# A change to a kernel

A Trainium2 kernel in raw Bass. Each change is traced through the code before it is run; then its result is given, and at the end why.

## The inputs

From the reference program:

~~~python
kernel_name = 'mk_gnn_resnorm_d2_gnn_r8_96c75d'
~~~

The reference program's inputs, by name, type and shape:

~~~text
x: float32 [12500, 64]
src: int32 [412500]
dst: int32 [412500]
edge_attr_2: float32 [412500, 2]
edge_attr_64: float32 [412500, 64]
L1_gnn_flux_Wh: float32 [3, 64, 64]
L1_gnn_flux_bh: float32 [3, 64]
L1_gnn_flux_Wo: float32 [64, 128]
L1_gnn_flux_bo: float32 [128]
L1_gnn_flux_ln_w: float32 [128]
L1_gnn_flux_ln_b: float32 [128]
L1_gnn_a_Wh: float32 [3, 64, 64]
L1_gnn_a_bh: float32 [3, 64]
L1_gnn_a_Wo: float32 [64, 64]
L1_gnn_a_bo: float32 [64]
L1_gnn_a_ln_w: float32 [64]
L1_gnn_a_ln_b: float32 [64]
~~~

## The kernel

This version passes the check below. Parts that the changes do not touch are left out, as marked.

~~~python
from contextlib import ExitStack, contextmanager
import concourse.bass as bass
import concourse.mybir as mybir
F32 = mybir.dt.float32
BF16 = mybir.dt.bfloat16
I32 = mybir.dt.int32
U8 = mybir.dt.uint8
FP8 = mybir.dt.float8e4
ALU = mybir.AluOpType
ACT = mybir.ActivationFunctionType
AX = mybir.AxisListType.X
P = 128
N = 12500
E = 412500
C = 64
K = 16
NB = 4
CH = -(-E // (P * K))
T = CH * K
EP = P * T
J = -(-N // P)
NP = P * J
# ... lines 23 to 29 stand in the diff
MANY = 4
PAIRS = J // 2
GN = 8
# ... lines 33 to 41 left out
N_LAST = N - (J - 1) * P
W4 = 2 * C + 2
ROW = 5 * C
JG = 14
NG = J // JG
GP = 8
PADP = max(p for p in range(1, P + 1) if 2 * (EP - E) % p == 0)
EPS = 1e-5
PAD_DST = 128 * P - 1
HE = 1024
TL = HE // P
HS = -(-E // HE)
SUB = HE // 2
SUBS = 2 * HS
ER = 4 * HE
RR = -(-E // ER)
# ... lines 58 to 67 left out
PARTS = GC // GB
BLKS = HQ * PARTS
RN = 4
# ... lines 71 to 77 stand in the diff
DONE = (HS - RB - (HS - RB) % RB - DONE_LAG * RB) // RB
DONE_PEEL = RB + (HS - RB) % RB + DONE_LAG * RB
HG = JG // 2
BLK2 = BLK + SLOTS + 8
J0 = 2 * DONE
JL = J - J0
assert 0 < DONE < PAIRS - 1 and JL > 1 and HS - RB > DONE_PEEL
CLEARS = 101
LONE_AT = (HS - 1) % RB
LONE_FIRST = LONE_AT + RB
LONES = (HS - LONE_FIRST + RB - 1) // RB
# ... lines 89 to 113 left out
def chunks(eng, body, total=CH, ring=NB, more=0):
# ... lines 115 to 132 left out
    def sem(name):
        held.append(nc.alloc_semaphore(name))
        return held[-1]
# ... lines 136 to 138 left out
class Chain:
    def __init__(self, eng, sem):
        self.eng, self.sem, self.base, self.n = eng, sem, 0, 0
    def link(self, ins):
        self.n += 1
        ins.then_inc(self.sem, 1)
        self.eng.wait_ge(self.sem, self.base + self.n)
    def at(self, base):
        self.base, self.n = base, 0
def build_program(nc, x, src, dst, nvec, fWh, fbh, fWo, fbo, flw, flb, aWh, abh, aWo, abo, alw, alb, out):
    scratch = lambda name, shape, dt=F32: nc.dram_tensor(name, shape, dt).ap()
    X = scratch("x_layer", (NP, C))
    XP = scratch("x_parts", (P, J * 3 * C), BF16)
    X1 = scratch("x_mid", (NP, C))
    S = scratch("running", (EP, C))
# ... lines 154 to 161 left out
    SRC2 = scratch("src_split", (EP, 2), BF16)
# ... lines 163 to 165 left out
    NEAR16 = scratch("near_ids", (RR * ER,), BF16)
# ... lines 167 to 171 left out
    with top:
        sb = lambda name, shape, dt=F32: top.enter_context(nc.sbuf_tensor(name, shape, dt))
# ... lines 174 to 186 left out
        picked = held.enter_context(nc.sbuf_tensor("picked", [P, PICKS, 2, SLOTS, 2], BF16))
        with ExitStack() as ctx:
# ... lines 189 to 195 left out
            src_in, dst_written = early_sem("early_src_in"), early_sem("early_dst_written")
# ... lines 197 to 200 left out
        with nc.If(general == 0):
            nc.all_engine_barrier()
            with semaphores(nc) as ahead_sem, nc.sbuf_tensor("edge_et", [P, RB, 4, TL], F32) as et:
                et_in = [ahead_sem(f"edge_et_in{b}") for b in range(2)]
                with ExitStack() as ctx:
                    x_parts = [ctx.enter_context(nc.sbuf_tensor(f"x_parts{i}", [P, J, 3 * C], BF16)) for i in range(2)]
# ... lines 207 to 243 left out
def prepare(nc, src, dst, DST, wide_src, dst_f, src_in, dst_written, ident, eps_col, ones, node_ramp, rises, row_key):
    with semaphores(nc) as sem_, ExitStack() as ctx:
        sem = lambda name: sem_(f"prep_{name}")
        sb = lambda name, shape, dt=F32: ctx.enter_context(nc.sbuf_tensor(f"prep_{name}", shape, dt))
        dst_i = sb("dst_i", [P, T], I32)
        firsts = sb("firsts", [P, NBLK])
        rise = sb("rise", [P, P])
        rises_ps = ctx.enter_context(nc.psum_tensor("rises_ps", [P, NBLK], F32))
        padded, src_padded, loaded, consts, order, pool_order = (
            sem(n) for n in ("padded", "src_padded", "loaded", "consts", "order", "pool_order"))
        firsts_ready, rises_seen, tables = (sem(n) for n in ("firsts_ready", "rises_seen", "tables"))
        mid = slice(NEAR, NEAR + T)
        block = ctx.enter_context(nc.Block())
        def bring_in(eng, own, e, signal, padded, count):
# ... lines 258 to 264 stand in the diff
            bring_in(sp, dst_i, dst, loaded, padded, 1)
            sp.wait_ge(tables, 1)
            sp.dma_start(DST[0:EP].rearrange("(p t) -> p t", p=P), dst_f).then_inc(dst_written, 16)
# ... lines 268 to 274 stand in the diff
                act.dma_start(wide_src[r.start + 1:r.stop + 1, 0:NEAR], rows[r, :]).then_inc(src_in, 16)
        @block.gpsimd
        def _(pool):
            o = Chain(pool, pool_order)
            o.link(pool.memset(rise[:, :], 0.0))
            o.link(pool.affine_select(out=rise[:, :], in_=rise[:, :], compare_op=ALU.not_equal, fill=1.0,
                                      base=0, pattern=[[-1, P]], channel_multiplier=1))
            pool.affine_select(out=rise[:, :], in_=rise[:, :], compare_op=ALU.not_equal, fill=-1.0,
                               base=1, pattern=[[-1, P]], channel_multiplier=1).then_inc(consts, 1)
# ... lines 284 to 291 left out
            pool.affine_select(out=ident[:, :], in_=ident[:, :], compare_op=ALU.not_equal, fill=1.0,
                               base=0, pattern=[[-1, P]], channel_multiplier=1).then_inc(consts, 1)
# ... lines 294 to 299 left out
        def _(dve):
            o = Chain(dve, order)
# ... lines 302 to 308 stand in the diff
            dve.memset(rises[:, NBLK:NBLK + 1], 1.0)
            for g in range(NG):
                dve.tensor_scalar(row_key[:, g:g + 1], dst_f[:, 0:1], -float(g * JG * P), None, ALU.add).then_inc(order, 1)
            o.n += NG
            dve.wait_ge(order, o.n)
            o.link(dve.memset(row_key[0:1, :], -float(NP)))
            dve.wait_ge(rises_seen, 1)
            o.link(dve.tensor_copy(rises[:, 0:NBLK], rises_ps[:, :]))
def prepare_general(nc, src, dst, nvec, NV, B, src_sb, keep, ident, ones, first_dst, lead_idx, goes_on, passes, ends_here):
    with semaphores(nc) as sem_, ExitStack() as ctx:
        sem = lambda name: sem_(f"all_{name}")
        sb = lambda name, shape, dt=F32: ctx.enter_context(nc.sbuf_tensor(f"all_{name}", shape, dt))
# ... lines 321 to 329 left out
        cleared, zeroed, loaded, listed, order, diag_ready, rows_seen, nv_done, b_zero = (
            sem(n) for n in ("cleared", "zeroed", "loaded", "listed", "order", "diag_ready", "rows_seen", "nv_done", "b_zero"))
        block = ctx.enter_context(nc.Block())
        @block.sync
        def _(sp):
            sp.wait_ge(cleared, 2)
            for own, e in ((dst_i[:, :], dst), (src_sb[:, :], src)):
                sp.dma_start(own[0:P - 1, :], e[0:(P - 1) * T].rearrange("(p t) -> p t", p=P - 1)).then_inc(loaded, 16)
                sp.dma_start(own[P - 1:P, 0:E_LAST], e[(P - 1) * T:E].rearrange("(p t) -> p t", p=1)).then_inc(loaded, 16)
# ... lines 339 to 351 left out
        def _(pool):
            pool.memset(zeros[:, :], 0.0).then_inc(zeroed, 1)
            pool.iota(part_row[:, :], pattern=[[1, 1]], base=0, channel_multiplier=T,
                      allow_small_or_imprecise_dtypes=True).then_inc(listed, 1)
# ... lines 356 to 360 left out
        def _(dve):
            o = Chain(dve, order)
            dve.memset(dst_i[:, :], PAD_DST).then_inc(cleared, 1)
# ... lines 364 to 368 left out
            dve.wait_ge(loaded, 64)
            o.link(dve.tensor_copy(dst_f[:, :], dst_i[:, :]))
            dve.tensor_scalar(diag[:, 0:P], ident[:, :], dst_f[:, 0:1], None, ALU.mult).then_inc(diag_ready, 1)
            dve.tensor_scalar(diag[:, P:2 * P], ident[:, :], dst_f[:, T - 1:T], None, ALU.mult).then_inc(diag_ready, 1)
# ... lines 373 to 376 left out
            dve.wait_ge(listed, 1)
# ... lines 378 to 386 left out
def find_nodes(nc, x, src, dst, nvec, XP, DST, SRC2, ET, NEAR16, BASE, BASE_F, work_buf, nv_buf, wide_src, src_in, dst_written,
               src_f, node_ramp, rises, row_key, ident, ones, cnt, has, rcnt, end_idx, start_idx, beyond, src_at, near_at, slot_at, picked):
    with semaphores(nc) as sem_, ExitStack() as ctx:
        sem = lambda name: sem_(f"find_{name}")
        sb = lambda name, shape, dt=F32: ctx.enter_context(nc.sbuf_tensor(f"find_{name}", shape, dt))
        node_id, start, at = sb("node_id", [P, J]), sb("start", [P, J + 1]), sb("at", [P, PAIRS])
# ... lines 393 to 397 left out
        hit = [sb(f"hit{i}", [P, HG, n]) for i, n in enumerate((BLK, BLK2))]
# ... lines 399 to 404 left out
        first_at, span_gap, past = sb("first_at", [1, 2 * HQ], I32), sb("span_gap", [1, 2 * HQ]), sb("past", [P, 1])
        tile_low = sb("tile_low", [P, 2 * HQ])
# ... lines 407 to 419 stand in the diff
        split, low, mid = same2[:, :].rearrange("p (t c) -> p t c", c=2), src_f[:, NEAR:NEAR + T].bitcast(I32), slice(NEAR, NEAR + T)
        end_ps, any_ps = (ctx.enter_context(nc.psum_tensor(n, [P, J], F32)) for n in ("end_ps", "any_ps"))
        banks = [ctx.enter_context(nc.psum_tensor(f"bank{i}", [P, 512], F32)) for i in range(6)]
        edge_ps = [b[:, 0:4 * RR].rearrange("p (t r) -> p t r", t=4) for b in banks[2:4]]
# ... lines 424 to 438 stand in the diff
        lanes_ready, placed = sem("lanes_ready"), sem("placed")
# ... lines 440 to 445 stand in the diff
            o = Chain(pool, pool_order)
            pool.iota(node_id[:, :], pattern=[[P, J]], base=0, channel_multiplier=1,
                      allow_small_or_imprecise_dtypes=True).then_inc(consts, 1)
            pool.iota(even_id[:, :], pattern=[[2 * P, PAIRS]], base=0, channel_multiplier=2,
                      allow_small_or_imprecise_dtypes=True).then_inc(consts, 1)
            pool.iota(odd_id[:, :], pattern=[[2 * P, PAIRS]], base=1, channel_multiplier=2,
                      allow_small_or_imprecise_dtypes=True).then_inc(consts, 1)
            pool.iota(done_by[:, :], pattern=[[RB * HE, DONE]], base=(DONE_PEEL - STORE_LAG) * HE, channel_multiplier=0,
# ... lines 454 to 458 left out
            pool.affine_select(out=down[:, :], in_=down[:, :], compare_op=ALU.not_equal, fill=1.0,
                               base=-1, pattern=[[-1, P]], channel_multiplier=1).then_inc(consts, 1)
            pool.memset(wrap[0:1, P - 1:P], 1.0).then_inc(consts, 1)
            o.link(pool.memset(place_of[:, :, :, :], 0.0))
            for k in range(2):
                for i in range(2):
                    pool.affine_select(out=place_of[:, k, i, :], in_=place_of[:, k, i, :], compare_op=ALU.not_equal, fill=1.0,
                                       base=k * P - i, pattern=[[1, P]], channel_multiplier=-2).then_inc(consts, 1)
            pool.wait_ge(dst_written, 32)
            for g in range(NG):
                pool.wait_ge(found, g + 1)
# ... lines 470 to 475 stand in the diff
                for i in range(2):
# ... lines 477 to 482 stand in the diff
            pe.wait_ge(consts, 11)
            for g in range(NG):
# ... lines 485 to 491 left out
            for k in range(NG):
                pe.wait_ge(lanes_ready, k + 1)
                for half in range(2):
                    for i in range(2):
                        mm = pe.matmul(start_ps[:, half, :], place_of[:, half, i, :], lane_start[:, i, k * HG:(k + 1) * HG],
                                       start=(i == 0), stop=(i == 1))
# ... lines 498 to 504 stand in the diff
                    turn = 8 * k + g
                    if turn >= 2:
                        pe.wait_ge(e_taken, turn - 1)
                    for t in range(4):
                        cols = slice((4 * u + t) * P, (4 * u + t + 1) * P)
                        of = e_src_f[:, cols] if f == 0 else e_near[:, cols] if f == 1 else e_nv[:, k % 2, cols, f - 2]
                        mm = pe.transpose(edge_ps[turn % 2][:, t, :], of, ident[0:RR, 0:RR])
                    mm.then_inc(e_turned, 1)
# ... lines 513 to 516 left out
            pe.matmul(any_ps[:, 0:1], ones[:, :], big[:, :], start=True, stop=True).then_inc(told, 1)
        @block.scalar
        def _(act):
# ... lines 520 to 526 stand in the diff
                    act.dma_start(to[0:96, :], rows[0:96, cols]).then_inc(e_in[b], 16)
                    act.dma_start(to[96:RR - 1, :], rows[96:RR - 1, cols]).then_inc(e_in[b], 16)
                    if over(k):
                        act.dma_start(to[RR - 1:RR, 0:over(k)], e[(RR - 1) * ER + k * HE:(RR - 1) * ER + k * HE + over(k)]
                                      .rearrange("(r t) -> r t", r=1)).then_inc(e_in[b], 16)
                rows = nvec[0:(RR - 1) * ER, :].rearrange("(r t) d -> r t d", t=ER)
                act.dma_start(e_nv[0:96, b, :, :], rows[0:96, cols, :]).then_inc(e_in[b], 16)
                act.dma_start(e_nv[96:RR - 1, b, :, :], rows[96:RR - 1, cols, :]).then_inc(e_in[b], 16)
                if over(k):
                    act.dma_start(e_nv[RR - 1:RR, b, 0:over(k), :], nvec[(RR - 1) * ER + k * HE:(RR - 1) * ER + k * HE + over(k), :]
                                  .rearrange("(r t) d -> r t d", r=1)).then_inc(e_in[b], 16)
            act.wait_ge(after_clear, 1)
# ... lines 539 to 548 stand in the diff
                    f, u = g // 2, g % 2
                    turn = 8 * k + g
                    act.wait_ge(e_turned, turn + 1)
                    to = work[:, b, :, f * TL + 4 * u:f * TL + 4 * u + 4]
                    if f == 0:
                        to = to.bitcast(I32)
                    act.activation(to, edge_ps[turn % 2][:, :, :].rearrange("p t r -> p r t"), ACT.Copy).then_inc(e_taken, 1)
                act.wait_ge(e_taken, 8 * k + 8)
# ... lines 557 to 565 stand in the diff
            act.wait_ge(e_based, 32)
            act.wait_ge(e_near_out, 16 * 8)
            act.wait_ge(e_stored, 16 * 4)
# ... lines 569 to 593 stand in the diff
            sp.wait_ge(spans, 1)
            for t in range(2 * HQ):
                at_edge = sp.value_load(first_at[0:1, t:t + 1], min_val=0, max_val=E - SPAN)
# ... lines 597 to 599 left out
        def _(dve):
            o = Chain(dve, order)
            dve.wait_ge(consts, 11)
# ... lines 603 to 623 stand in the diff
                o.link(dve.tensor_scalar(low, wide_src[:, mid], 7, None, ALU.logical_shift_right))
                o.link(dve.tensor_copy(split[:, :, 1], low))
# ... lines 626 to 657 stand in the diff
                if d == 1:
                    dve.wait_ge(src_out, 16)
                into = same_sum if d == 1 else same
                o.link(dve.tensor_tensor(into, src_f[:, NEAR:NEAR + T], src_f[:, NEAR - d:NEAR - d + T], ALU.is_equal))
                if d > 1:
                    o.link(dve.tensor_tensor(same_sum, same_sum, same, ALU.add))
            def gaps():
                dve.wait_ge(e_after, 32)
                oe.link(dve.tensor_tensor(gap[:, 0:7], base[:, 1:8], base[:, 0:7], ALU.subtract))
# ... lines 667 to 671 left out
                dve.sem_inc(e_tables, 1)
# ... lines 673 to 675 left out
            for g in range(NG):
# ... lines 677 to 680 left out
                for b, tiles in enumerate(in_bank):
                    own, n = slice(tiles[0], tiles[-1] + 1), len(tiles)
                    lanes = slice(g * HG + tiles[0], g * HG + tiles[-1] + 1)
                    o.link(dve.tensor_tensor(less[:, own, :], rows_of(g, b)[:, :, 0:NBLK], even_id[:, lanes].unsqueeze(2).broadcast_to([P, n, NBLK]), ALU.is_lt))
                    o.link(dve.tensor_scalar(at[:, lanes], rows_of(g, b)[:, :, NBLK], -1.0, float(T), ALU.add, ALU.mult))
                dve.sem_inc(row_used, 1)
                o.link(dve.tensor_reduce(t[:, js], less[:, :, :], AX, ALU.add))
# ... lines 688 to 695 stand in the diff
                dve.wait_ge(fetched[g], 16 * HG)
                for i, (ids, n) in enumerate(((even_id, BLK), (odd_id, BLK2))):
                    o.link(dve.tensor_tensor(hit[i][:, :, :], near[:, lanes, 0:n], ids[:, lanes].unsqueeze(2).broadcast_to([P, HG, n]), ALU.is_lt))
                    o.link(dve.tensor_reduce(t[:, lanes], hit[i][:, :, :], AX, ALU.add))
# ... lines 700 to 702 left out
                o.link(dve.tensor_copy(start[:, js].rearrange("p (m k) -> p k m", k=2), start_ps))
                o.link(dve.tensor_copy(slot_at[:, js], start[:, js]))
                if g == 1:
# ... lines 706 to 718 stand in the diff
            o.link(dve.tensor_scalar(span_high, ids, 7, None, ALU.logical_shift_right))
            o.link(dve.tensor_scalar(span_base, ids, float(J), None, ALU.mult))
            o.link(dve.scalar_tensor_tensor(ids, span_high, -float(P * J - 1), span_base, ALU.mult, ALU.add))
            o.link(dve.tensor_copy(span_base, span_dst))
            o.link(dve.tensor_tensor(near_at[:, :, :].rearrange("p k (i c) -> p k i c", i=2),
                                     span_base.rearrange("p (k i c) -> p k i c", i=2, c=GC),
                                     tile_low[:, :].rearrange("p (k i) -> p k i", i=2).unsqueeze(3).broadcast_to([P, HQ, 2, GC]), ALU.subtract))
# ... lines 726 to 741 left out
            dve.tensor_tensor(big[:, :], big[:, :], most[:, :], ALU.add).then_inc(asked, 1)
# ... lines 743 to 755 left out
def gather_rows(pool, XP, src_at, rows, used, fetched, before, ahead=None):
# ... lines 757 to 768 left out
def first_layer(nc, SRC2, A, XP, XP2, parts, rcnt, cnt, ident, src_at, near_at, slot_at, picked, values, win):
    now, new = parts
    with semaphores(nc) as sem_, ExitStack() as ctx:
        sem = lambda name: sem_(f"one_{name}")
        sb = lambda name, shape, dt=F32: ctx.enter_context(nc.sbuf_tensor(f"one_{name}", shape, dt))
        value = sb("value", [P, 2 * J])
        slot = sb("slot", [P, 2, 2, P], BF16)
        slot_id, mask, high_base = sb("slot_id", [P, SLOTS]), sb("mask", [P, 2, SLOTS], BF16), sb("high_base", [P, 1])
# ... lines 777 to 780 left out
        xp = sb("xp", [P, 2, 3, C], BF16)
        rows = sb("rows", [P, 2, 2 * GB, 3 * C], BF16)
# ... lines 783 to 789 left out
        listed, hot_ready, counted, taken, issued, storing = (
            sem(n) for n in ("listed", "hot_ready", "counted", "taken", "issued", "storing"))
        summed, made, order, values_set = (sem(n) for n in ("summed", "made", "order", "values_set"))
        sel_ready, used, edge_made, edge_order, tabled = (sem(n) for n in ("sel_ready", "used", "edge_made", "edge_order", "tabled"))
        x_in = [sem(f"x_in{g}") for g in range(NG)]
# ... lines 795 to 797 left out
        def _(pool):
            pool.iota(value[:, :], pattern=[[1, 2 * J]], base=0, channel_multiplier=0,
                      allow_small_or_imprecise_dtypes=True).then_inc(listed, 1)
            pool.iota(slot_id[:, :], pattern=[[1, SLOTS]], base=0, channel_multiplier=0,
                      allow_small_or_imprecise_dtypes=True).then_inc(listed, 1)
# ... lines 803 to 841 left out
        def _(dve):
            o = Chain(dve, order)
            oe = Chain(dve, edge_order)
            om = Chain(dve, mask_order)
            dve.wait_ge(listed, 2)
# ... lines 847 to 867 left out
            def trim(h):
                om.at(h.c)
                own = picked[:, h.place % PICKS, :, :, 0]
# ... lines 871 to 874 left out
                dve.scalar_tensor_tensor(own, own, 1.0, mask[:, :, :], ALU.add, ALU.mult).then_inc(masked, 1)
# ... lines 876 to 901 left out
        def _(pe):
# ... lines 903 to 915 left out
            def step(h, more=True):
                for s in range(QUADS):
# ... lines 918 to 931 left out
                    if s == 2:
                        if early(h, 2):
                            for g in range(NG):
                                pe.wait_ge(x_in[g], 16)
# ... lines 936 to 953 left out
        def _(act):
            for g in range(NG):
                cols = slice(g * JG * 3 * C, (g + 1) * JG * 3 * C)
                act.dma_start(now[:, g * JG:(g + 1) * JG, :].rearrange("p j c -> p (j c)"), XP[:, cols]).then_inc(x_in[g], 16)
            def list_slots(h):
# ... lines 959 to 963 left out
                act.activation(slot[:, h.b, 1, :], turned_ps[:, 1, :], ACT.Identity, bias=high_base[:, 0:1]).then_inc(slots_ready, 1)
            def step(h, more=True):
# ... lines 966 to 968 left out
                for s in range(QUADS):
# ... lines 970 to 972 left out
                    act.activation(to, count[s % 2][:, :, 0:4 * J].rearrange("p b (n v) -> p v b n", n=2),
                                   ACT.Copy, saturate=True).then_inc(taken, 1)
# ... lines 975 to 993 left out
        i, at = (m * 2 * GB + e) // GC, (m * 2 * GB + e) % GC
# ... lines 995 to 997 left out
def split3(o, dve, whole, parts, rest):
    o.link(dve.tensor_copy(parts[0], whole))
    o.link(dve.tensor_tensor(rest, whole, parts[0], ALU.subtract))
    o.link(dve.tensor_copy(parts[1], rest))
    o.link(dve.tensor_tensor(rest, rest, parts[1], ALU.subtract))
    o.link(dve.tensor_copy(parts[2], rest))
# ... lines 1004 to 1010 left out
        self.at = 2 * (h.fifth - 1) if edge else 2 * h.c + 2 * HQ
# ... lines 1012 to 1020 left out
def later_layers(nc, A, XP2, XP3, parts, rcnt, src_at, near_at, values, win, x, T5, X1, Y3, eps_col, ident,
                 fWh, fbh, fWo, fbo, flw, flb, aWh, alw, alb, ET, et, et_in):
    with semaphores(nc) as sem_, ExitStack() as ctx:
        sem = lambda name: sem_(f"two_{name}")
        sb = lambda name, shape, dt=F32: ctx.enter_context(nc.sbuf_tensor(f"two_{name}", shape, dt))
        xw, rest = sb("xw", [P, 2, C]), sb("rest", [P, 2, C])
        xp = sb("xp", [P, 2, 3, C], BF16)
        rows = sb("rows", [P, PARTS, 2 * GB, 3 * C], BF16)
# ... lines 1029 to 1054 left out
        cleared, loaded, setup = sem("cleared"), sem("loaded"), sem("setup")
        names = "squares rooted normed turned x_ready h_ready m_ready y_ready y_done o_ready o_used sq_ready var2 std_ready row_done y3_done"
        sems = {k: sem(k) for k in names.split()}
        row_stored = [sem(f"row_stored{b}") for b in range(RN)]
        x_in = [sem(f"x_in{b}") for b in range(RN)]
# ... lines 1060 to 1067 left out
        def _(act):
            def set_up():
                act.wait_ge(cleared, 3)
                for half in range(2):
                    r = slice(C * half, C * half + C)
                    for i in range(3):
                        act.dma_start(W[r, i, r], fWh[i, :, :]).then_inc(loaded, 16)
                        act.dma_start(bh[r, i:i + 1], fbh[i, :].rearrange("(c o) -> c o", o=1)).then_inc(loaded, 16)
                    act.dma_start(WY[r, r], aWh[0, :, :]).then_inc(loaded, 16)
                    act.dma_start(wo[r, :], fWo).then_inc(loaded, 16)
                for t, a in ((bo, fbo), (flw_b, flw), (flb_b, flb), (alw_b, alw), (alb_b, alb)):
                    act.dma_start(t[:, :], a.partition_broadcast(P)).then_inc(loaded, 16)
# ... lines 1080 to 1091 left out
            def flux_root(n):
                act.wait_ge(sems["var2"], n + 1)
                act.activation(ssq[:, :], ssq[:, :], ACT.Sqrt, bias=eps_col[:, 0:1], scale=1.0 / (2 * C)).then_inc(sems["std_ready"], 1)
            def node(it, final=False):
# ... lines 1096 to 1098 left out
                act.activation(stat[:, :], stat[:, :], ACT.Sqrt, bias=eps_col[:, 0:1], scale=1.0 / C).then_inc(sems["rooted"], 1)
# ... lines 1100 to 1104 left out
                act.activation(xT[:, :], tp, ACT.Copy).then_inc(sems["x_ready"], 1)
# ... lines 1106 to 1118 left out
        def _(sp):
            def load(h, layer):
                b = (h.b2 + layer) % 2
                if not layer and early(h, 2):
                    return
                sp.wait_ge(summed, layer * DP + h.c - 1)
                sp.dma_start(win[:, b, :, :, :].rearrange("p h j n -> p (h j n)"), A[bass.ds(pair_of(h, layer) * P, P), :]).then_inc(brought[b], 16)
# ... lines 1126 to 1163 left out
        def _(pe):
# ... lines 1165 to 1169 left out
            def first(it):
# ... lines 1171 to 1187 left out
            def step(h, layer, ending=False):
# ... lines 1189 to 1201 left out
                for at in range(2 * J):
                    half, j = at // J, at % J
# ... lines 1204 to 1222 left out
        def _(dve):
            o = Chain(dve, order)
            oe = Chain(dve, edge_order)
# ... lines 1226 to 1271 left out
            base = oi.n
# ... lines 1273 to 1276 left out
            def flux_in(m, slot, turn, full):
# ... lines 1278 to 1285 left out
                part = [y3[:, slot, :, i, :] for i in range(3)]
# ... lines 1287 to 1310 left out
            def norm(it, sums, done, final=False):
                if not final:
                    oi.at(base + it.n * LINKS - (LINKS - FIRST_LINKS) if from_item(it, 1) else base)
                own = xn[:, it.slot, :, :]
# ... lines 1315 to 1363 left out
def bring(nc, X, x3):
    with semaphores(nc) as sem, nc.Block() as block:
        loaded = sem("x3_loaded")
# ... lines 1367 to 1372 left out
        sem = lambda name: sem_(f"{tag}_{name}")
        sb = lambda name, shape, dt=F32: ctx.enter_context(nc.sbuf_tensor(f"{tag}_{name}", shape, dt))
        rows = sb("rows", [P, NB, K, C])
# ... lines 1376 to 1436 left out
    sem = lambda name: sem_(f"{tag}_m_{name}")
    sb = lambda name, shape, dt=F32: ctx.enter_context(nc.sbuf_tensor(f"{tag}_m_{name}", shape, dt))
# ... lines 1439 to 1466 left out
        pool.indirect_dma_start(S, bass.IndirectOffsetOnAxis(ap=lead_idx[:, 0:1], axis=0), carried[:, 0:width], None,
                                compute_op=ALU.add).then_inc(mended, 16)
# ... lines 1469 to 1472 left out
        sem = lambda name: sem_(f"{tag}_{name}")
        sb = lambda name, shape, dt=F32: ctx.enter_context(nc.sbuf_tensor(f"{tag}_{name}", shape, dt))
# ... lines 1475 to 1533 left out
def edge_pass(nc, src, LONE, T5, X1, Y3, ET, et, et_in, NEAR16, BASE, BASE_F, ACC, ident, eps_col, aWh, abh, aWo, abo, cnt, alw, alb, out):
# ... lines 1535 to 1537 left out
    with semaphores(nc) as sem_, ExitStack() as ctx:
        sem = lambda name: sem_(f"edge_{name}")
        sb = lambda name, shape, dt=F32: ctx.enter_context(nc.sbuf_tensor(f"edge_{name}", shape, dt))
        ps = lambda name, shape: ctx.enter_context(nc.psum_tensor(f"edge_{name}", shape, F32))
        rows = sb("rows", [P, RB, TL, W5])
# ... lines 1543 to 1574 left out
        node_sums, own = sb("node_sums", [P, 2, SC]), sb("own", [P, 2, W5])
# ... lines 1576 to 1584 left out
        sums_ps, part, kept = ps("sums_ps", [P, 512]), ps("part", [P, TL, C]), ps("kept", [P, 512])
# ... lines 1586 to 1616 left out
        def store(eng, h, u, at=None):
# ... lines 1618 to 1627 left out
        def _(sp):
            L = sems["loaded"]
            sp.dma_start(base_i[:, :], BASE.rearrange("(o s) -> o s", o=1)[:, 0:SUBS + 2]).then_inc(sems["base_in"], 16)
            first = src[LONE_FIRST * HE:(LONE_FIRST + (LONES - 1) * RB) * HE].rearrange("(k t) -> k t", t=RB * HE)[:, 0:P]
# ... lines 1632 to 1653 left out
            bases = []
# ... lines 1655 to 1925 left out
        def _(dve):
# ... lines 1927 to 1950 left out
            dve.wait_ge(sems["loaded"], n_loaded)
# ... lines 1952 to 1971 left out
            base = o.n
# ... lines 1973 to 2086 left out
            oe = Chain(dve, sems["order_e"])
# ... lines 2088 to 2106 left out
def node_mlps(nc, x, x3, X1, T4, B, start_idx, eps_col, ident, fWh, fbh, fWo, fbo, flw, flb, aWh, alw, alb):
    PAD_J = -(-J // GP) * GP
    NGP = PAD_J // GP
    with semaphores(nc) as sem_, ExitStack() as ctx:
        sem = lambda name: sem_(f"mlp_{name}")
        sb = lambda name, shape, dt=F32: ctx.enter_context(nc.sbuf_tensor(f"mlp_{name}", shape, dt))
        ps = lambda name, shape: ctx.enter_context(nc.psum_tensor(f"mlp_{name}", shape, F32))
# ... lines 2114 to 2141 left out
        real = [min(GP, J - g * GP) for g in range(NGP)]
        @block.sync
        def _(sp):
            L = sems["loaded"]
# ... lines 2146 to 2178 left out
            dve.wait_ge(sems["loaded"], n_loaded)
# ... lines 2180 to 2291 left out
def flux_pass(nc, T4, B, NV, S4, src_sb, keep, first_dst, run_end, ident, eps_col, aWh, abh, aWo, abo):
    Q = K // 2
    H = K * C // 512
    with semaphores(nc) as sem_, ExitStack() as ctx:
        sem = lambda name: sem_(f"flux_{name}")
        sb = lambda name, shape, dt=F32: ctx.enter_context(nc.sbuf_tensor(f"flux_{name}", shape, dt))
        ps = lambda name, shape: ctx.enter_context(nc.psum_tensor(f"flux_{name}", shape, F32))
        rows = sb("rows", [P, NB, K, ROW])
# ... lines 2300 to 2339 left out
            L = sems["loaded"]
# ... lines 2341 to 2471 left out
        def _(dve):
# ... lines 2473 to 2478 left out
            dve.wait_ge(sems["loaded"], n_loaded)
# ... lines 2480 to 2488 left out
            base = o.n
# ... lines 2490 to 2512 left out
            def combine(h):
# ... lines 2514 to 2539 left out
                first = run[:, h.b2, :, 0]
# ... lines 2541 to 2554 left out
def final(nc, S4, T4, X1, out, run_end, carried, ident, goes_on, passes, ends_here, lead_idx, end_idx,
          has, cnt, eps_col, alw, alb):
    with semaphores(nc) as sem_, ExitStack() as ctx:
        sem = lambda name: sem_(f"fin_{name}")
        sb = lambda name, shape, dt=F32: ctx.enter_context(nc.sbuf_tensor(f"fin_{name}", shape, dt))
        sums = sb("sums", [P, 2, JG, W4])
        own = sb("own", [P, 2, JG, 2 * C])
# ... lines 2562 to 2567 left out
        mended, order, loaded, squares, rooted, used, done, stored = (
# ... lines 2569 to 2653 left out
~~~

## The check

Each version is built for the chip and then run in the instruction-level simulator with its race detector on. The run must end, and the outputs must be finite and agree with the reference within bounds. A version can fail by a data race, a semaphore race, a deadlock, NaN or inf, wrong values, a read of memory that it has not written, or a refusal by the build. The simulator fills memory that was never written with NaN and refuses most reads of bytes that still belong to an earlier tile.

## Change 1, to the kernel above

~~~diff
--- before.py
+++ after.py
@@ -23,7 +23,9 @@
 SLOTS = 64
 BLK = 32
 NBLK = T // BLK
-NEAR = 7
+NEAR = 5
+XR = 4
+STRETCH = 101
 PICKS = 5
 PICKED = 3
 TB = 512 // (NBLK + 1)
@@ -71,7 +73,7 @@
 X_Y, X_F0, X_N, X_F1, X_W, X_B = 0, C, 2 * C, 2 * C + 2, 3 * C + 2, 4 * C + 2
 S_W, S_U, S_N = 0, C, 2 * C
 assert SUBS + 2 <= RR * ER // SUB and RR < P and RR > 96 and NP >= N + NW
-assert J % JG == 0 and CH > NB and P == 128 and J < P and T % BLK == 0 and 2 * SLOTS == P and JG % 2 == 0
+assert J % JG == 0 and CH > NB and P == 128 and J < P and T % BLK == 0 and T % STRETCH == 0 and STRETCH >= SLOTS and 2 * SLOTS == P and JG % 2 == 0
 assert GC % GB == 0 and BLKS == DP - 1 and DP % 2 == 1 and BLKS % 2 == 0 and PARTS == 5
 DONE_LAG = 3
 STORE_LAG = 12
@@ -258,7 +260,8 @@
             rows = e[0:(P - 1) * T].rearrange("(p t) -> p t", p=P - 1)
             eng.dma_start(own[0:96, :], rows[0:96, :]).then_inc(signal, 16)
             eng.wait_ge(padded, count)
-            eng.dma_start(own[96:P - 1, :], rows[96:P - 1, :]).then_inc(signal, 16)
+            eng.dma_start(own[96:112, :], rows[96:112, :]).then_inc(signal, 16)
+            eng.dma_start(own[112:P - 1, :], rows[112:P - 1, :]).then_inc(signal, 16)
             eng.dma_start(own[P - 1:P, 0:E_LAST], e[(P - 1) * T:E].rearrange("(p t) -> p t", p=1)).then_inc(signal, 16)
         @block.sync
         def _(sp):
@@ -268,7 +271,7 @@
             sp.dma_start(DST[EP:EP + BLK2].rearrange("(p t) -> p t", p=1), dst_f[P - 1:P, E_LAST:E_LAST + BLK2]).then_inc(dst_written, 16)
         @block.scalar
         def _(act):
-            act.wait_ge(loaded, 48)
+            act.wait_ge(loaded, 64)
             bring_in(act, wide_src[:, mid], src, src_in, src_padded, 2)
             rows = src[0:(P - 1) * T].rearrange("(p t) -> p t", p=P - 1)[:, T - NEAR:T]
             for r in (slice(0, 112), slice(112, P - 1)):
@@ -302,7 +305,7 @@
             dve.memset(dst_i[96:P, E_LAST:T], PAD_DST).then_inc(padded, 1)
             dve.memset(wide_src[0:1, 0:NEAR], -1).then_inc(src_padded, 1)
             dve.memset(eps_col[:, :], EPS)
-            dve.wait_ge(loaded, 48)
+            dve.wait_ge(loaded, 64)
             dve.tensor_copy(dst_f, dst_i[:, :]).then_inc(tables, 1)
             dve.wait_ge(tables, 1)
             dve.tensor_copy(firsts[:, :], dst_f.rearrange("p (b e) -> p b e", e=BLK)[:, :, 0]).then_inc(firsts_ready, 1)
@@ -407,13 +410,14 @@
         done_by, late = sb("done_by", [1, DONE]), flat[0:1, 4 * 2 * HQ * GC:4 * 2 * HQ * GC + DONE]
         e_dst, e_src = sb("e_dst", [RR, 2, HE], I32), sb("e_src", [RR, 2, HE], I32)
         e_nv = nv_buf[0:RR, :].rearrange("r (b e d) -> r b e d", b=2, d=2)
-        e_dst_f, e_src_f, e_near, e_near16 = sb("e_dst_f", [RR, HE]), sb("e_src_f", [RR, HE]), sb("e_near", [RR, HE]), sb("e_near16", [RR, HE], BF16)
+        e_src_f, e_near, e_near16 = sb("e_src_f", [RR, HE]), sb("e_near", [RR, HE]), sb("e_near16", [RR, HE], BF16)
+        base_below = sb("base_below", [RR, 8])
         base, base_i, after, gap = sb("base", [RR, 8]), sb("base_i", [RR, 8], I32), sb("after", [RR, 2], I32), sb("gap", [RR, 8])
         wide = sb("wide", [P, 1])
-        hits, most, t, u, end = sb("hits", [P, NBLK]), sb("most", [P, 1]), sb("t", [P, J]), sb("u", [P, J]), sb("end", [P, J])
+        hits, most, t, u, end = sb("hits", [P, T // STRETCH]), sb("most", [P, 1]), sb("t", [P, J]), sb("u", [P, J]), sb("end", [P, J])
         big = sb("big", [P, 1])
         real = sb("real", [P, 1])
-        x0 = sb("x0", [P, 2, JG, C])
+        x0 = sb("x0", [P, XR, JG, C])
         xp = sb("xp", [P, 2, JG, 3 * C], BF16)
         same2 = sb("same2", [P, 2 * T], BF16)
         same, same_sum = same2[:, 0:T], same2[:, T:2 * T]
@@ -424,15 +428,16 @@
         start_ps = banks[5][:, 0:JG].rearrange("p (k m) -> p k m", k=2)
         in_bank = [range(k, min(k + TB, HG)) for k in range(0, HG, TB)]
         rows_of = lambda g, b: banks[g % 2 * 3 + b][:, 0:TB * (NBLK + 1)].rearrange("p (j c) -> p j c", j=TB)[:, 0:len(in_bank[b]), :]
-        e_order, e_clear, e_ready, e_turned, e_taken, e_stored, e_near_out, e_based, e_tables, e_after, after_clear = (
-            sem(n) for n in ("e_order", "e_clear", "e_ready", "e_turned", "e_taken", "e_stored", "e_near_out", "e_based",
+        e_order, e_clear, e_turned, e_taken, e_stored, e_near_out, e_based, e_tables, e_after, after_clear = (
+            sem(n) for n in ("e_order", "e_clear", "e_turned", "e_taken", "e_stored", "e_near_out", "e_based",
                              "e_tables", "e_after", "after_clear"))
         e_in = [sem(f"e_in{b}") for b in range(2)]
         consts, order, pool_order, starts, ends, asked, told, slots_in, slots_listed = (
             sem(n) for n in ("consts", "order", "pool_order", "starts", "ends", "asked", "told", "slots_in", "slots_listed"))
-        x_in, x_out = ([sem(f"{n}{b}") for b in range(2)] for n in ("x_in", "x_out"))
+        x_in, x_out = [sem(f"x_in{b}") for b in range(XR)], [sem(f"x_out{b}") for b in range(2)]
+        x_cast, x_less, x_masked, based, near_cast = (sem(n) for n in ("x_cast", "x_less", "x_masked", "based", "near_cast"))
         spans, spans_in = sem("spans"), sem("spans_in")
-        x_clear, x_split = sem("x_clear"), sem("x_split")
+        x_clear = sem("x_clear")
         flagged, row_seen, row_used = (sem(n) for n in ("flagged", "row_seen", "row_used"))
         found = sem("found")
         src_split, src_out = sem("src_split"), sem("src_out")
@@ -440,6 +445,9 @@
         fetched = [sem(f"fetched{g}") for g in range(NG)]
         block = ctx.enter_context(nc.Block())
         over = lambda k: max(0, min(HE, E_ROW - k * HE))
+        x_order = [(g, i) for first in range(0, NG, 2) for i in range(3) for g in range(first, min(first + 2, NG))]
+        cast_at = lambda g, i: 1 + x_order.index((g, i))
+        less_at = lambda g, i: 1 + [at for at in x_order if at[1] < 2].index((g, i))
         n_edges = lambda k: sum(16 * 3 * (3 if over(i) else 2) for i in range(k % 2, k + 1, 2))
         @block.gpsimd
         def _(pool):
@@ -470,6 +478,12 @@
                 for j in range(g * HG, (g + 1) * HG):
                     pool.indirect_dma_start(near[:, j, :], None, DST.rearrange("(e o) -> e o", o=1),
                                             bass.IndirectOffsetOnAxis(ap=near_idx[:, j:j + 1], axis=0)).then_inc(fetched[g], 16)
+            def clear(k):
+                pool.wait_ge(e_turned, 8 * k + 8)
+                pool.memset(e_dst[96:RR, k, :], PAD_DST).then_inc(e_clear, 1)
+                pool.memset(e_src[96:RR, k, :], 0).then_inc(e_clear, 1)
+                pool.memset(e_nv[96:RR, k, :, :], 0.0).then_inc(e_clear, 1)
+            clear(0)
             pool.wait_ge(slots_listed, 1)
             pool.wait_ge(src_out, 16)
             for q in range(PICKED):
@@ -477,6 +491,7 @@
                     j = 2 * (HQ + q) + i
                     pool.indirect_dma_start(picked[:, q, i, :, :].rearrange("p s c -> p (s c)"), None, SRC2,
                                             bass.IndirectOffsetOnAxis(ap=slot_at[:, j:j + 1], axis=0)).then_inc(slots_in, 16)
+            clear(1)
             pool.wait_ge(slots_in, 16 * 2 * PICKED)
         @block.tensor
         def _(pe):
@@ -498,7 +513,7 @@
                 mm.then_inc(placed, 1)
                 if k >= 4:
                     continue
-                pe.wait_ge(e_ready, k + 1)
+                pe.wait_ge(near_cast, 5 * (k + 1))
                 pe.wait_ge(e_in[k % 2], n_edges(k))
                 for g in range(8):
                     f, u = g // 2, g % 2
@@ -520,7 +535,7 @@
             def load(k):
                 b = k % 2
                 if k >= 2:
-                    act.wait_ge(e_clear, k - 1)
+                    act.wait_ge(e_clear, 3 * (k - 1))
                 cols = slice(k * HE, (k + 1) * HE)
                 for to, e in ((e_dst[:, b, :], dst), (e_src[:, b, :], src)):
                     rows = e[0:(RR - 1) * ER].rearrange("(r t) -> r t", t=ER)
@@ -539,10 +554,40 @@
             act.dma_start(after[0:RR - 2, :], dst[ER:(RR - 1) * ER].rearrange("(r t) -> r t", t=ER)[:, 0:2]).then_inc(e_after, 16)
             act.dma_start(after[RR - 2:RR - 1, :], dst[(RR - 1) * ER:(RR - 1) * ER + 2].rearrange("(r t) -> r t", t=2)).then_inc(e_after, 16)
             act.wait_ge(dst_written, 32)
+            def edges(k):
+                b = k % 2
+                act.wait_ge(e_in[b], n_edges(k))
+                act.wait_ge(based, k + 1)
+                if k:
+                    act.wait_ge(e_turned, 8 * k)
+                    act.wait_ge(e_near_out, 32 * k)
+                for u in range(2):
+                    half, below = slice(u * SUB, (u + 1) * SUB), base_below[:, 2 * k + u:2 * k + u + 1]
+                    act.activation(e_near[:, half], e_dst[:, b, half], ACT.Identity, bias=below).then_inc(near_cast, 1)
+                    act.activation(e_near16[:, half], e_dst[:, b, half], ACT.Identity, bias=below).then_inc(near_cast, 1)
+                act.activation(e_src_f[:, :], e_src[:, b, :], ACT.Copy).then_inc(near_cast, 1)
+            def split_x():
+                part = lambda g, i: xp[:, g % 2, :, i * C:(i + 1) * C]
+                for first in range(0, NG, 2):
+                    for i in range(3):
+                        for g in range(first, min(first + 2, NG)):
+                            if i == 0:
+                                act.wait_ge(x_in[g % XR], 16 * (g // XR + 1 + (g == NG - 1)))
+                                if g == NG - 1:
+                                    act.wait_ge(x_masked, 1)
+                                if g >= 2:
+                                    act.wait_ge(x_out[g % 2], 16 * (g // 2))
+                            else:
+                                act.wait_ge(x_less, less_at(g, i - 1))
+                            act.activation(part(g, i), x0[:, g % XR, :, :], ACT.Copy).then_inc(x_cast, 1)
             for k in range(2):
                 load(k)
+            edges(0)
+            split_x()
             for k in range(4):
                 b = k % 2
+                if k:
+                    edges(k)
                 if k >= 2:
                     act.wait_ge(e_stored, 16 * (k - 1))
                 for g in range(8):
@@ -557,9 +602,10 @@
                 act.dma_start(ET[:, k, :], work[:, b, :, :].rearrange("p r f -> p (r f)")).then_inc(e_stored, 16)
                 if k < 2:
                     load(k + 2)
-                edges = NEAR16.rearrange("(r t) -> r t", t=ER)[:, k * HE:(k + 1) * HE]
+                listed = NEAR16.rearrange("(r t) -> r t", t=ER)[:, k * HE:(k + 1) * HE]
+                act.wait_ge(near_cast, 5 * (k + 1))
                 for r in (slice(0, 96), slice(96, RR)):
-                    act.dma_start(edges[r, :], e_near16[r, :]).then_inc(e_near_out, 16)
+                    act.dma_start(listed[r, :], e_near16[r, :]).then_inc(e_near_out, 16)
             act.wait_ge(e_tables, 1)
             act.dma_start(BASE.rearrange("(r s) -> r s", r=RR), base_i[:, :]).then_inc(e_based, 16)
             act.dma_start(BASE_F.rearrange("(r s) -> r s", r=RR), base[:, :]).then_inc(e_based, 16)
@@ -569,25 +615,25 @@
         @block.sync
         def _(sp):
             def load(g):
-                if g >= 2:
-                    sp.wait_ge(x_split, g - 1)
+                if g >= XR:
+                    sp.wait_ge(x_cast, cast_at(g - XR, 2))
                 elif g == 0:
                     sp.wait_ge(x_clear, 1)
                 whole = min(JG, J - 1 - g * JG)
-                sp.dma_start(x0[:, g % 2, 0:whole, :],
-                             x[g * JG * P:(g * JG + whole) * P, :].rearrange("(j p) c -> p j c", p=P)).then_inc(x_in[g % 2], 16)
+                sp.dma_start(x0[:, g % XR, 0:whole, :],
+                             x[g * JG * P:(g * JG + whole) * P, :].rearrange("(j p) c -> p j c", p=P)).then_inc(x_in[g % XR], 16)
                 if whole < JG:
-                    sp.dma_start(x0[0:N_LAST, g % 2, JG - 1, :], x[(J - 1) * P:N, :]).then_inc(x_in[g % 2], 16)
-            for g in range(NG + 1):
-                if g < NG:
-                    load(g)
-                if g == 1:
-                    sp.wait_ge(src_split, 2)
-                    sp.dma_start(SRC2.rearrange("(p t) c -> p (t c)", p=P), split.rearrange("p t c -> p (t c)")).then_inc(src_out, 16)
-                if g:
-                    sp.wait_ge(x_split, g)
-                    sp.dma_start(XP[:, (g - 1) * JG * 3 * C:g * JG * 3 * C],
-                                 xp[:, (g - 1) % 2, :, :].rearrange("p j c -> p (j c)")).then_inc(x_out[(g - 1) % 2], 16)
+                    sp.dma_start(x0[0:N_LAST, g % XR, JG - 1, :], x[(J - 1) * P:N, :]).then_inc(x_in[g % XR], 16)
+            for g in range(XR):
+                load(g)
+            sp.wait_ge(src_split, 2)
+            sp.dma_start(SRC2.rearrange("(p t) c -> p (t c)", p=P), split.rearrange("p t c -> p (t c)")).then_inc(src_out, 16)
+            for g in range(NG):
+                sp.wait_ge(x_cast, cast_at(g, 2))
+                sp.dma_start(XP[:, g * JG * 3 * C:(g + 1) * JG * 3 * C],
+                             xp[:, g % 2, :, :].rearrange("p j c -> p (j c)")).then_inc(x_out[g % 2], 16)
+                if g + XR < NG:
+                    load(g + XR)
             for b in range(2):
                 sp.wait_ge(x_out[b], 16 * len(range(b, NG, 2)))
             sp.wait_ge(src_out, 16)
@@ -603,21 +649,23 @@
             o.link(dve.memset(start[:, J:J + 1], float(E)))
             dve.memset(after[:, :], N - 1).then_inc(after_clear, 1)
             dve.memset(wide[:, :], 0.0)
-            dve.memset(x0[:, (NG - 1) % 2, :, :], 0.0).then_inc(x_clear, 1)
+            dve.memset(x0[:, (NG - 1) % XR, :, :], 0.0).then_inc(x_clear, 1)
             o.link(dve.tensor_scalar(real[:, :], node_id[:, J - 1:J], float(N), None, ALU.is_lt))
             def split_x():
-                for g in range(NG):
-                    b = g % 2
-                    n_in = g // 2 + 1 + (g == NG - 1)
-                    dve.wait_ge(x_in[b], 16 * n_in)
-                    if g >= 2:
-                        dve.wait_ge(x_out[b], 16 * (g // 2))
-                    if g == NG - 1:
-                        o.link(dve.tensor_scalar(x0[:, b, JG - 1, :], x0[:, b, JG - 1, :], real[:, 0:1], None, ALU.mult))
-                    split3(o, dve, x0[:, b, :, :], [xp[:, b, :, i * C:(i + 1) * C] for i in range(3)], x0[:, b, :, :])
-                    dve.sem_inc(x_split, 1)
+                def mask():
+                    g = NG - 1
+                    dve.wait_ge(x_in[g % XR], 16 * (g // XR + 2))
+                    dve.tensor_scalar(x0[:, g % XR, JG - 1, :], x0[:, g % XR, JG - 1, :], real[:, 0:1], None, ALU.mult).then_inc(x_masked, 1)
+                for first in range(0, NG, 2):
+                    if first == NG - 1:
+                        mask()
+                    for i in range(2):
+                        for g in range(first, min(first + 2, NG)):
+                            dve.wait_ge(x_cast, cast_at(g, i))
+                            own = x0[:, g % XR, :, :]
+                            dve.tensor_tensor(own, own, xp[:, g % 2, :, i * C:(i + 1) * C], ALU.subtract).then_inc(x_less, 1)
             def split_src():
-                dve.wait_ge(src_in, 16 * 5)
+                dve.wait_ge(src_in, 16 * 6)
                 o.link(dve.tensor_scalar(low, wide_src[:, mid], P - 1, None, ALU.bitwise_and))
                 o.link(dve.tensor_copy(split[:, :, 0], low))
                 dve.sem_inc(src_split, 1)
@@ -626,32 +674,17 @@
                 dve.sem_inc(src_split, 1)
                 o.link(dve.tensor_copy(src_f[:, :], wide_src))
             oe = Chain(dve, e_order)
-            def edges(k):
-                b = k % 2
+            def bases(k):
+                b, at = k % 2, slice(2 * k, 2 * k + 2)
                 dve.wait_ge(e_in[b], n_edges(k))
-                if k:
-                    dve.wait_ge(e_turned, 8 * k)
-                    dve.wait_ge(e_near_out, 32 * k)
-                oe.link(dve.tensor_copy(e_dst_f[:, :], e_dst[:, b, :]))
-                at = base[:, 2 * k:2 * k + 2]
-                oe.link(dve.tensor_scalar(at, e_dst_f[:, :].rearrange("r (s e) -> r s e", e=SUB)[:, :, 0], float(N - 1), None, ALU.min))
+                first = e_dst[:, b, :].rearrange("r (s e) -> r s e", e=SUB)[:, :, 0]
+                oe.link(dve.tensor_scalar(base[:, at], first, float(N - 1), None, ALU.min))
                 if k == 0:
                     oe.link(dve.memset(base[0:1, 0:1], 0.0))
-                oe.link(dve.tensor_tensor(e_near[:, :].rearrange("r (s e) -> r s e", e=SUB), e_dst_f[:, :].rearrange("r (s e) -> r s e", e=SUB),
-                                          at.unsqueeze(2).broadcast_to([RR, 2, SUB]), ALU.subtract))
-                oe.link(dve.tensor_copy(e_near16[:, :], e_near[:, :]))
-                oe.link(dve.tensor_copy(e_src_f[:, :], e_src[:, b, :]))
-                dve.sem_inc(e_ready, 1)
-            def clear(k):
-                b = k % 2
-                if k < 2:
-                    dve.wait_ge(e_turned, 8 * k + 8)
-                    dve.memset(e_dst[96:RR, b, :], PAD_DST)
-                    dve.memset(e_src[96:RR, b, :], 0)
-                    dve.memset(e_nv[96:RR, b, :, :], 0.0).then_inc(e_clear, 1)
+                dve.tensor_scalar(base_below[:, at], base[:, at], -1.0, None, ALU.mult).then_inc(based, 1)
             def alike(d):
                 if d > NEAR:
-                    o.link(dve.tensor_reduce(hits[:, :], same_sum.rearrange("p (b e) -> p b e", e=BLK), AX, ALU.add))
+                    o.link(dve.tensor_reduce(hits[:, :], same_sum.rearrange("p (b e) -> p b e", e=STRETCH), AX, ALU.add))
                     o.link(dve.tensor_reduce(most[:, :], hits[:, :], AX, ALU.max))
                     o.link(dve.tensor_scalar(most[:, :], most[:, :], float(MANY), None, ALU.is_ge))
                     return
@@ -688,8 +721,8 @@
                 o.link(dve.tensor_scalar(t[:, js], t[:, js], -1.0, 0.0, ALU.add, ALU.max))
                 o.link(dve.scalar_tensor_tensor(at[:, js], t[:, js], float(BLK), at[:, js], ALU.mult, ALU.add))
                 dve.tensor_copy(near_idx[:, js], at[:, js]).then_inc(found, 1)
-                if g == 2:
-                    split_src()
+            bases(0)
+            split_src()
             split_x()
             for g in range(NG):
                 js, lanes = slice(g * JG, (g + 1) * JG), slice(g * HG, (g + 1) * HG)
@@ -706,13 +739,13 @@
                     dve.sem_inc(slots_listed, 1)
                     o.link(dve.tensor_scalar(first_at[:, :], start[0:1, 0:2 * HQ], float(E - SPAN), None, ALU.min))
                     dve.sem_inc(spans, 1)
-                if g < 4:
-                    edges(g)
-                    alike(2 * g + 1)
-                    clear(g)
-                    alike(2 * g + 2)
-                elif g == 4:
+                if g < 3:
+                    bases(g + 1)
+                if g == 3:
                     gaps()
+                if g < NEAR:
+                    alike(g + 1)
+            alike(NEAR + 1)
             dve.sem_inc(starts, 1)
             dve.wait_ge(spans_in, 16 * 4 * HQ)
             ids = src_at[:, :, :].rearrange("p t c -> p (t c)")
~~~

### Trace

1. The diff in order.
 - Constants: NEAR 7→5, new XR=4, STRETCH=101, plus an assert.
 - `bring_in`: row block 96..126 becomes two DMAs, with `loaded` waits 48→64.
 - `find_nodes` tiles: `e_dst_f` gone, `base_below` added, `hits` [P,32], `x0` with four slots.
 - Semaphores: `e_ready` and `x_split` gone; `x_cast`, `x_less`, `x_masked`, `based`, `near_cast` and two more `x_in` added.
 - Pool takes `clear(k)`. PE waits on `near_cast`.
 - ACT takes the edge casts and the x casts. SP loads run four deep.
 - DVE keeps subtracts, mask and `bases`; `split_src`, `gaps` and `alike` move. `src_in` wait 80→96.

2. Constants. CH = ceil(412500/2048) = 202, so T = 3232 = 32·101 and NBLK = 101. J=98, NG=7, RR=101, N_LAST=84. T % 101 = 0 and 101 ≥ 64, so the assert holds. `same_sum` as (b e) with e=101 gives 32 columns, the width of `hits`.

3. `bring_in` counts. There are now DMAs for 0:96, 96:112, 112:127 and the last row: 4·16=64 on `loaded`, matching both waits. For src, 4 plus 2 edge-column DMAs = 6, and `dve.wait_ge(src_in, 16 * 6)` asks 96. The new pieces stay behind `eng.wait_ge(padded, count)`, so the memset of rows 96.. is ordered before them. The columns 0:NEAR get row 0 from the memset and rows 1..127 from the two act DMAs.

4. Edge loads. E minus 100·4096 leaves 2900, so over(k) is 1024, 1024, 852, 0. n_edges = 144, 144, 288, 240. Buffers 0 and 1 are filled whole on first use, so only loads 2 and 3 need padding. They wait `e_clear` 3 and 6; each `clear` gives three increments. Could a clear(1) increment meet the wait for 3? clear(1) needs `e_turned` 16, which needs ACT's edges(1), which ACT issues after load(2). No.

5. Does Pool's memset of `e_dst[96:RR, k]` overtake a reader? It waits `e_turned` 8k+8. PE reached that only after `near_cast` 5(k+1), meaning all ACT casts of `e_dst` and `e_src` completed. These in turn waited `based` k+1, raised by DVE's last op in `bases`, after the `oe.link` on the read of `e_dst`. PE's own reads of `e_nv` are finished in order. Every reader is covered, and memset on SBUF is legal for Pool.

6. ACT casts. `near_cast` counts two halves × two plus one = 5. For k≥1 the overwrite of `e_near` and `e_src_f` waits `e_turned` 8k, and `e_near16` waits `e_near_out` 32k (two DMAs of 16 per k). The NEAR16 store waits `near_cast` 5(k+1) first. `below` is [101,1] fp32 from `base_below[:, 2k+u]`, written before `based`. DVE computed dst minus base; now dst plus (-base), both small integers, so the same values; the bf16 rounding sees the same difference. The Trainium skill's ScalarE page gives fp32 internal compute with scale and bias as one fused step. Int32 inputs to ACT are not ruled out by it, and the skill does not treat them separately; the old code writes I32 from ACT.

7. x ring. Slots for g=0..6: 0,1,2,3,0,1,2. Only g=6 has two DMAs (whole=13). On `x_in[2]`: 16 for g=2, 32 for g=6, total 48. ACT asks 16·(1+1+1)=48; mask asks 16·(1+2)=48. g=4 asks 32 on `x_in[0]`, right. Load(4) comes after `x_cast` ≥ cast_at(0,2)=5, so load 0 has long been consumed and no early-completion mix is possible. `x_clear` clears slot 2, ordered before all loads through load(0) on the SP queue.

8. x handshake. x_order starts (0,0),(1,0),(0,1),(1,1),(0,2),(1,2). ACT's loops and DVE's loops follow it; less_at(0,0)=1, less_at(1,0)=2, less_at(0,1)=3, the order DVE issues. Middle: g=2,i=0 waits `x_out[0]` 16, the store of g=0; g=4 waits 32. Last: g=6 waits 48 plus `x_masked`; cast_at(6,0)=19, cast_at(6,2)=21. In-place subtract i=1 waits cast(g,1), which waited less(g,0), closing the read-after-write on `x0`. The xp part read by the subtract is held until less(g,i), before any g+2 cast.

9. Stale rows 84..127 of tile 13 in slot 2: they hold group 2's residue, finite. The residue's last writer is the subtract of (2,1), before cast(2,2), before load(6), before the mask's wait. Multiplying by `real` gives 0.

10. Deadlock test. SP: four loads, then `src_split` 2, then store 0. DVE: `bases(0)` needs load(0) by ACT; then `split_src`; then `split_x`. ACT: load 0, load 1, edges(0) on `based` 1, split_x. Store 0 gives `x_out` for g=2; store 2 precedes load(6), which frees mask. No cycle there.

11. Second phase. DVE g=0 needs `fetched[0]`, issued by Pool before clear(0). PE k=0 places, then turns eight groups with ACT. Pool clear(0) passes; ACT load(2), store, edges(1) needing `based` 2 from DVE g=0's `bases(1)`. PE places k=1 before its edge work, so DVE g=1 lists slots; Pool gathers, then clear(1) on `e_turned` 16; ACT load(3). DVE `bases(3)` at g=2 waits 240 on `e_in[1]`, and its producers never need DVE beyond g=1. The chain ends.

12. `gaps()` at g=3 follows `bases(3)` at g=2, so all eight base columns exist. alike(1..5) run at g=0..4 and alike(6) reduces before `starts`. alike(1) waits `src_out`, protecting `split` in same2. The wider stretch and shorter reach only change when the general path is chosen: about 505 pairs per stretch over 12500 ids, far from 4 hits if sources are spread; and that path computes the same result.

13. Names. `edges` in ACT is no longer shadowed, since the slice is now `listed`. `e_dst_f` has no printed use left. Growth: +7168 −4096 +32 −276 −8, about 2.8 KB; the total cannot be formed. Semaphores grow by five.

14. PSUM: ACT reads banks 2 and 3 as before, and the new ACT work touches SBUF only.

15. Forecast: no fault was met. The riskiest new access is Pool's memset of `e_dst` against the casts now on ACT, closed by `pool.wait_ge(e_turned, 8 * k + 8)` with PE's `near_cast` wait. What remains is space and unseen lines.

Verdict before the run: it passes the check (chance of passing: 84 in 100).

### Result

The version passed the check. It also gave the right result on a Trainium2 chip.

## Why change 1 passed

A near version failed with a data race:

~~~text
RaceCondition: Single-core race (core 0)
READ(find_x0) without proper synchronization with prior op WRITE(find_x0) that updates find_x_in2 to 16, but this READ only waited on find_x_in2 >= 0. The prior op is SDMA packets on HWDGE queue of SP (qSPDynamicHW) engines 0,1,2,3,4,5,6,7,8,9,10,11,12,13,14,15 (#8 on engine 0).
Prior Instruction I-853 :  SP DMACopy out=[dt.float32@find_x0_set+1792:[[3584, 128], [64, 14], [1, 64]]] in=[dt.float32@in_x_set+229376:[[64, 128], [8192, 14], [1, 64]]] queue=qSPDynamicHW mode=Copy oob_is_err=True cce_op=AluOpType.bypass single_packet=False ant_dge_precooked=True  update:S[find_x_in2]+=16
[cut]
~~~

From that version to this one:

~~~diff
--- before.py
+++ after.py
@@ -447,5 +447,6 @@
         over = lambda k: max(0, min(HE, E_ROW - k * HE))
         x_order = [(g, i) for first in range(0, NG, 2) for i in range(3) for g in range(first, min(first + 2, NG))]
-        x_step = lambda g, i: 1 + [at for at in x_order if i == 2 or at[1] < 2].index((g, i))
+        cast_at = lambda g, i: 1 + x_order.index((g, i))
+        less_at = lambda g, i: 1 + [at for at in x_order if at[1] < 2].index((g, i))
         n_edges = lambda k: sum(16 * 3 * (3 if over(i) else 2) for i in range(k % 2, k + 1, 2))
         @block.gpsimd
@@ -578,5 +579,5 @@
                                     act.wait_ge(x_out[g % 2], 16 * (g // 2))
                             else:
-                                act.wait_ge(x_less, x_step(g, i - 1))
+                                act.wait_ge(x_less, less_at(g, i - 1))
                             act.activation(part(g, i), x0[:, g % XR, :, :], ACT.Copy).then_inc(x_cast, 1)
             for k in range(2):
@@ -616,5 +617,5 @@
             def load(g):
                 if g >= XR:
-                    sp.wait_ge(x_cast, x_step(g - XR, 2))
+                    sp.wait_ge(x_cast, cast_at(g - XR, 2))
                 elif g == 0:
                     sp.wait_ge(x_clear, 1)
@@ -629,5 +630,5 @@
             sp.dma_start(SRC2.rearrange("(p t) c -> p (t c)", p=P), split.rearrange("p t c -> p (t c)")).then_inc(src_out, 16)
             for g in range(NG):
-                sp.wait_ge(x_cast, x_step(g, 2))
+                sp.wait_ge(x_cast, cast_at(g, 2))
                 sp.dma_start(XP[:, g * JG * 3 * C:(g + 1) * JG * 3 * C],
                              xp[:, g % 2, :, :].rearrange("p j c -> p (j c)")).then_inc(x_out[g % 2], 16)
@@ -661,5 +662,5 @@
                     for i in range(2):
                         for g in range(first, min(first + 2, NG)):
-                            dve.wait_ge(x_cast, x_step(g, i))
+                            dve.wait_ge(x_cast, cast_at(g, i))
                             own = x0[:, g % XR, :, :]
                             dve.tensor_tensor(own, own, xp[:, g % 2, :, i * C:(i + 1) * C], ALU.subtract).then_inc(x_less, 1)
~~~

The weak point is the x split. DVE's subtract reads and writes `x0[:, g % XR, :, :]` but has no wait on `x_in` of its own. It relies on ACT, which waits `x_in[g % XR]` before the i = 0 cast and then raises `x_cast`. The line that carries this order is `dve.wait_ge(x_cast, cast_at(g, i))`, where `cast_at` indexes the full `x_order`. For (2, 0) it asks 7, and the seventh increment is that very cast.

In the near version `x_step(g, i)` with i below 2 indexed only the entries with `at[1] < 2`, so (2, 0) asked 5. The fifth cast is (0, 2), so the subtract could start before ACT had waited for slot 2. The message fits: offset 1792 is 2·14·64, slot 2; source offset 229376 is 28·128·64, group 2; the READ had only `find_x_in2 >= 0`. The reader is not named; it is likely DVE's `tensor_tensor` for (2, 0).

For ACT's `x_less` waits and SP's i = 2 waits the old and new functions give equal values. The rule comes from the code and the message: a wait must count every increment made before the one it needs.

The trace in hindsight. The forecast was right. Steps 7 and 8 decided it, by counting `x_in` and following `x_order` through the ACT and DVE loops. Step 8 spelled out `less_at` values and cast_at(6,0)=19, but not DVE's first critical wait, cast_at(2,0)=7, nor that the subtract gets its `x_in` order only through ACT. Step 15 named the Pool memset of `e_dst` as the riskiest access, while the near version broke in the x handshake.

Step 12's "that path computes the same result" rests on left-out lines. Step 13's space total was left open, and the passing build settles it. The pass in the simulator and on the chip also settles step 6's doubt about int32 inputs to `act.activation` for this kernel.

To carry over. When one semaphore counts interleaved steps and a consumer reaches a DMA's data only through another engine's increment, recompute each wait value against the full list of increments on that semaphore, especially at the first item of the second group.
